# A change to a kernel

A Trainium2 kernel in raw Bass. Each change is traced through the code before it is run; then its result is given, and at the end why.

## The inputs

The reference program's inputs, by name, type and shape:

~~~text
L0_attn_x: float32 [2, 2048, 256]
L0_attn_Wq: float32 [256, 256]
L0_attn_bq: float32 [256]
L0_attn_Wk: float32 [256, 256]
L0_attn_bk: float32 [256]
L0_attn_Wv: float32 [256, 256]
L0_attn_bv: float32 [256]
L0_attn_Wo: float32 [256, 256]
L0_attn_bo: float32 [256]
L0_ffn_w1: float32 [8, 256, 128]
L0_ffn_b1: float32 [8, 128]
L0_ffn_w2: float32 [8, 128, 256]
L0_ffn_b2: float32 [8, 256]
L0_ffn_centroids: float32 [8, 256]
L0_ffn_w_route: float32 [8, 256]
L0_c: float32 [2, 256]
L0_wmod: float32 [256, 1536]
~~~

## The kernel

This version passes the check below. Parts that the changes do not touch are left out, as marked.

~~~python
import math
import concourse.bass as bass
from concourse import mybir
from contextlib import ExitStack
F32 = mybir.dt.float32
F32R = mybir.dt.float32r
ALU = mybir.AluOpType
ACT = mybir.ActivationFunctionType
AXX = mybir.AxisListType.X
P = 128
LN_EPS = 1e-5
DEN_EPS = 1e-6
NORM_EPS2 = 1e-24
GATE_MIN = 0.25
class Unit:
    def __init__(self, it, h, n_units, per_batch):
        self.it, self.h, self.n_units, self.per_batch = it, h, n_units, per_batch
    def plus(self, d):
        k = self.h + d
        return Unit(self.it + k // 2 if k // 2 else self.it, k % 2, self.n_units, self.per_batch)
    def __bool__(self):
        return not isinstance(self.it, int) or 0 <= 2 * self.it + self.h < self.n_units
    def nth(self, i):
        return isinstance(self.it, int) and 2 * self.it + self.h == i
    def count(self, n=1, c=0):
        return self.it * (2 * n) + (self.h * n + c)
    def tile(self, t):
        return self.it * 4 + (2 * self.h + t)
    def batch(self):
        return self.it // (self.per_batch // 2)
def wait(eng, sem, value):
    if isinstance(value, int) and value <= 0:
# ... lines 33 to 39 stand in the diff
    NE, _, HID = w1.shape
    NC = E // P
    NT = S // P
    NU = NT // 2
    UPB = NU // B
    D = 16
    NH = E // D
    assert NC == 2 and HID == P and NE == 8 and B == 2 and UPB % 2 == 0 and NU >= 8
    NP = NE // 2
    ctx = ExitStack()
    with ctx:
        def sb(name, shape, dt=F32):
            return ctx.enter_context(nc.sbuf_tensor(name, shape, dt))
        def sem(name):
            return ctx.enter_context(nc.semaphore(name))
        def unit(u):
            return Unit(u // 2, u % 2, NU, UPB)
        def pipeline(eng, step, start, loop_from, loop_to, stop=NU):
            for u in range(start, loop_from):
                step(unit(u))
            with eng.Fori(loop_from // 2, loop_to // 2) as it:
                for h in range(2):
                    step(Unit(it, h, NU, UPB))
            for u in range(loop_to, stop):
                step(unit(u))
        x_sb = sb("x_sb", [P, NT, E])
        q_sb = sb("q_sb", [P, NT, E])
        ident = sb("ident", [P, P])
        ones_r = sb("ones_r", [P, P], F32R)
        ones_f = ones_r[:, :].bitcast(F32)
# ... lines 70 to 75 left out
        c_den = sb("c_den", [P, NC, B])
        c_rec = sb("c_rec", [P, NC, B])
        c_silu = sb("c_silu", [P, NC, B])
# ... lines 79 to 82 left out
        mod_col = sb("mod_col", [P, 4, B])
        mod_row = sb("mod_row", [P, B, 4, E])
# ... lines 85 to 87 left out
        wqkv_raw = q_sb[:, 0:NC * 3, :].rearrange("p (c k) e -> p c (k e)", c=NC)
        m_hi = sb("m_hi", [P, B, NC, E], F32R)
        m_lo = sb("m_lo", [P, B, NC, E], F32R)
        qz_hi = sb("qz_hi", [P, NC, E], F32R)
        qz_lo = sb("qz_lo", [P, NC, E], F32R)
        hid = sb("hid", [P, 2, 2, 2 * P])
        hid_g = sb("hid_g", [P, 2, 2, 2 * P])
# ... lines 95 to 114 stand in the diff
        w_hi = sb("w_hi", [P, 2 * NE, E], F32R)
# ... lines 116 to 125 stand in the diff
        stats = sb("stats", [P, 2, 2, 6])
        mv = sb("mv", [P, 2, 2, 2])
# ... lines 128 to 133 left out
        tr_hi = sb("tr_hi", [P, 2, NC, 2 * P], F32R)
        tr_lo = sb("tr_lo", [P, 2, NC, 2 * P], F32R)
        e_sb = sb("e_sb", [P, 2, 2 * E])
        sel_f = e_sb[:, :, :].rearrange("p t (e q) -> p (t e) q", q=P)
        k_sb = sb("k_sb", [P, 2, 2, E])
# ... lines 139 to 145 stand in the diff
        den = sb("den", [P, 2, NH])
        den_e = sb("den_e", [P, 2, NH])
# ... lines 148 to 156 left out
        g_exp = sb("g_exp", [P, 2, NE])
        g_sel = sb("g_sel", [P, 2, NE])
# ... lines 159 to 165 stand in the diff
        d_c = sem("d_c"); d_wmod = [sem(f"d_wmod{k}") for k in range(3)]; d_qkv = sem("d_qkv"); d_wo = sem("d_wo")
        d_w = sem("d_w"); d_small = sem("d_small")
        x_in = [sem(f"x_in{h}") for h in range(2)]
        y_out = [sem(f"y_out{h}") for h in range(2)]
        const_step = sem("const_step"); const_ready = sem("const_ready")
        c_exp_ready = sem("c_exp_ready"); silu_step = sem("silu_step"); c_rep_ready = sem("c_rep_ready")
# ... lines 172 to 181 stand in the diff
        a_qk = sem("a_qk"); a_v = sem("a_v"); a_exp = sem("a_exp"); a_vs = sem("a_vs"); a_neg = sem("a_neg")
        a_fm = sem("a_fm"); a_ks = sem("a_ks"); a_kst = sem("a_kst"); a_kv = sem("a_kv"); a_acc = sem("a_acc")
        acc_zero = sem("acc_zero")
        f_ksum = sem("f_ksum"); f_ksrow = sem("f_ksrow"); f_step = sem("f_step"); f_kvm = sem("f_kvm")
        f_m = sem("f_m"); f_m_read = sem("f_m_read"); f_ready = sem("f_ready")
        o_prod = sem("o_prod"); o_den = sem("o_den"); o_z = sem("o_z"); o_qz = sem("o_qz"); o_tp = sem("o_tp")
        o_hi = sem("o_hi"); o_lo = sem("o_lo"); o_y = sem("o_y"); o_x1 = sem("o_x1")
        e_st = sem("e_st"); e_stats = sem("e_stats"); e_rstd = sem("e_rstd"); e_xc = sem("e_xc")
        e_h = sem("e_h"); e_sq = sem("e_sq"); e_n2 = sem("e_n2"); e_rn = sem("e_rn")
        e_tp = sem("e_tp"); e_hi = sem("e_hi"); e_lo = sem("e_lo")
        e_route = sem("e_route"); e_lgs = sem("e_lgs"); e_lgT = sem("e_lgT"); e_gstep = sem("e_gstep")
        e_shift = sem("e_shift"); e_gexp = sem("e_gexp"); e_gnat = sem("e_gnat"); e_gTp = sem("e_gTp")
        e_gT = sem("e_gT")
        e_f1 = sem("e_f1"); e_gb = sem("e_gb"); e_gelu = sem("e_gelu"); e_mul = sem("e_mul")
        e_hhi = sem("e_hhi"); e_hlo = sem("e_hlo"); e_f2 = sem("e_f2"); e_yg = sem("e_yg"); e_y = sem("e_y")
        met_v = sem("met_v"); met_g = sem("met_g"); met_t = sem("met_t")
        def wait_alone(eng, met, on, value):
            wait(eng, on, value)
            if not isinstance(value, int):
                eng.sem_inc(met, 1)
        block = ctx.enter_context(nc.Block())
        @block.sync
        def _(sp):
            def load_x(it, h):
                t = it * 4 + 2 * h
                wait(sp, x_in[h], it * 16)
                sp.dma_start(x_sb[:, bass.ds(t, 2), :], x_tiles[:, bass.ds(t, 2), :]).then_inc(x_in[h], 16)
# ... lines 209 to 215 stand in the diff
            for to, of in small:
                sp.dma_start(to, of).then_inc(d_small, 16)
# ... lines 218 to 227 left out
            def store(u):
                wait(sp, e_y, u.count(1, 1))
                sp.dma_start(out_tiles[:, bass.ds(u.tile(0), 2), :],
                             x_sb[:, bass.ds(u.tile(0), 2), :]).then_inc(y_out[u.h], 16)
            pipeline(sp, store, 0, 2, NU - 2)
# ... lines 233 to 235 left out
        def _(pool):
            gp = nc.gpsimd
            gp.memset(ident[:, :], 0.0).then_inc(const_step, 1)
            gp.memset(sel_f[:, :, :], 0.0).then_inc(const_step, 1)
            gp.memset(head_mask[:, :], 1.0).then_inc(const_step, 1)
# ... lines 241 to 253 left out
            gp.affine_select(out=heads, in_=heads, compare_op=ALU.is_ge, fill=0.0,
                             base=D - 1, pattern=[[D, P // D], [0, D]], channel_multiplier=-1)\
              .then_inc(const_ready, 1)
            gp.memset(k_sum[:, :, :], 0.0).then_inc(a_kst, 1)
            def rstd_a(u):
                h = u.h
                wait(pool, a_stats, u.count(1, 1))
                wait(pool, a_xn, u.count(1, -1))
                gp.tensor_tensor(rstd[:, h, :], var_eps[:, h, :], minus_half[:, 0:2], ALU.pow).then_inc(a_pow, 1)
                wait(pool, a_pow, u.count(1, 1))
                gp.tensor_tensor(neg_mr[:, h, :], neg_mean[:, h, :], rstd[:, h, :], ALU.mult).then_inc(a_rstd, 1)
            def split_lo(u):
# ... lines 266 to 268 left out
                gp.tensor_tensor(tr_lo[:, h, :, :], tr_f[:, h, :, :], tr_hi[:, h, :, :].bitcast(F32), ALU.subtract)\
                  .then_inc(a_lo, 1)
            def add_ksum(u):
                b = u.batch()
                for t in range(2):
                    wait(pool, a_fm, u.count(2, t + 1))
# ... lines 275 to 280 stand in the diff
                if u.plus(1):
# ... lines 282 to 287 stand in the diff
            split_lo(u0)
            def make_prod(u):
                if u.nth(0):
                    pool.wait_ge(f_ksrow, 1)
                if u.nth(5):
                    pool.wait_ge(f_ksrow, B)
                wait_alone(pool, met_g, o_z, u.count(1, 0))
                gp.tensor_tensor(prod[:, :, :], q_sb[:, bass.ds(u.tile(0), 2), :],
                                 ksum_row[:, bass.ds(u.batch(), 1), :].to_broadcast([P, 2, E]),
                                 ALU.mult).then_inc(o_prod, 1)
            def make_qz(u):
                wait(pool, o_z, u.count(1, 1))
                wait_alone(pool, met_g, o_tp, u.count(1, 0))
                q4 = q_sb[:, bass.ds(u.tile(0), 2), :].rearrange("p t (h d) -> p (t h) d", d=D)
                n4 = qz[:, :, :].rearrange("p t (h d) -> p (t h) d", d=D)
                z4 = z[:, :, :].rearrange("p t (h o) -> p (t h) o", o=1).to_broadcast([P, 2 * NH, D])
                gp.tensor_tensor(n4, q4, z4, ALU.mult).then_inc(o_qz, 1)
            def rstd_e(u):
                wait(pool, e_stats, u.count(1, 1))
                wait(pool, e_h, u.count(1, -1))
                if u.nth(0):
                    pool.wait_ge(a_xn, NU)
                gp.tensor_tensor(rstd[:, u.h, :], var_eps[:, u.h, :], minus_half[:, 0:2], ALU.pow)\
                  .then_inc(e_rstd, 1)
            def norm_e(u):
                wait(pool, e_n2, u.count(1, 1))
                wait(pool, e_gnat, u.count(1, -1))
                gp.tensor_tensor(h_rn[:, u.h, :], h_n2c[:, u.h, :], minus_half[:, 0:2], ALU.pow)\
                  .then_inc(e_rn, 1)
            def lo_e(u, p):
                s = p % 2
                wait(pool, e_hhi, u.count(NP, p + 1))
                wait(pool, e_f2, u.count(NP, p - 1))
                gp.tensor_tensor(hid_lo[:, s, :, :], hid_g[:, s, :, :], hid_hi[:, s, :, :].bitcast(F32),
                                 ALU.subtract).then_inc(e_hlo, 1)
            def exp_gates(u):
                wait_alone(pool, met_g, e_shift, u.count(1, 1))
                gp.tensor_tensor(g_exp[:, :, :].rearrange("p t e -> p (t e)"), euler[:, :],
                                 shifted[:, :, :].rearrange("p t e -> p (t e)"), ALU.pow).then_inc(e_gexp, 1)
            def add_experts(u):
                wait_alone(pool, met_g, e_yg, u.count(1, 1))
                xt = x_sb[:, bass.ds(u.tile(0), 2), :]
                gp.tensor_tensor(xt, xt, y_g[:, :, :], ALU.add).then_inc(e_y, 1)
            def step_e(u):
                if u.plus(4):
                    make_prod(u.plus(4))
                if u.plus(1):
                    norm_e(u.plus(1))
                if u:
                    lo_e(u, 0)
                if u.plus(-1):
                    add_experts(u.plus(-1))
                if u:
# ... lines 341 to 350 stand in the diff
                    rstd_e(u.plus(3))
            pipeline(gp, step_a, 0, 2, NU - 4, NU - 2)
            make_prod(u0)
            step_a(unit(NU - 2))
            make_qz(u0)
            make_prod(unit(1))
            make_qz(unit(1))
            step_a(unit(NU - 1))
            add_ksum(unit(NU - 1))
            rstd_e(u0)
# ... lines 361 to 367 stand in the diff
            ac = nc.scalar
            wmod_chunks = wmod.rearrange("(c p) n -> p c n", p=P)
# ... lines 370 to 374 left out
            ac.activation(c_exp[:, :, :], c_sb[:, :, :], ACT.Exp, scale=-1.0).then_inc(c_exp_ready, 1)
            def normalise(u):
                wait(act, a_rstd, u.count(1, 1))
                wait(act, a_tp, u.count(1, -1))
                for t in range(2):
                    last = ac.activation(nat[:, u.h, t, :], x_sb[:, u.tile(t), :], ACT.Identity,
                                         bias=neg_mr[:, u.h, t:t + 1], scale=rstd[:, u.h, t:t + 1])
                last.then_inc(a_xn, 1)
# ... lines 383 to 391 left out
            def negative_part(u, t):
                wait(act, a_qk, u.count(2, t + 1))
                if u.nth(0):
                    act.wait_ge(sel_ready, 1)
                ac.activation(e_sb[:, t, :], bank[2 + t][:, :], ACT.Relu, scale=-1.0).then_inc(a_neg, 1)
            def exp_qk(u, t):
                wait(act, a_neg, u.count(2, t + 1))
                ac.activation(e_sb[:, t, :], e_sb[:, t, :], ACT.Exp, scale=-1.0).then_inc(a_exp, 1)
# ... lines 400 to 419 left out
            def hi_o(u):
                wait(act, o_tp, u.count(1, 1))
                wait(act, o_y, u.count(2, 0))
                ac.activation(qz_hi[:, :, :].rearrange("p c n -> p (c n)"), bank[0][:, :], ACT.Copy).then_inc(o_hi, 1)
            def square(u):
                wait(act, e_h, u.count(1, 1))
                wait(act, e_n2, u.count(1, -1))
                for t in range(2):
                    wait(act, e_sq, u.count(2, t))
                    ac.activation(sq[:, :], nat[:, u.h, t, :], ACT.Square,
                                  accum_out=h_n2[:, u.h, t:t + 1]).then_inc(e_sq, 1)
            def hi_e(u):
                wait(act, e_tp, u.count(1, 1))
                wait(act, e_f1, u.count(NP, -NP))
                ac.activation(tr_hi[:, u.h, :, :].rearrange("p c n -> p (c n)"), bank[0][:, :], ACT.Copy)\
# ... lines 435 to 445 stand in the diff
                wait(act, e_mul, u.count(NP, p - 1))
                for j in range(2):
                    e = 2 * p + j
                    last = ac.activation(hid[:, s, j, :], bank[2 + s][:, 2 * P * j:2 * P * (j + 1)], ACT.Gelu,
                                         bias=b1_sb[:, e:e + 1])
                last.then_inc(e_gelu, 1)
            def hi_hid(u, p):
# ... lines 453 to 455 left out
                ac.activation(hid_hi[:, s, :, :].rearrange("p j n -> p (j n)"),
                              hid_g[:, s, :, :].rearrange("p j n -> p (j n)"), ACT.Copy).then_inc(e_hhi, 1)
            def step_e(u):
                n = u.plus(1)
                if u:
                    gelu(u, 0)
                if u.plus(3):
                    hi_o(u.plus(3))
                if u:
                    hi_hid(u, 0)
                if n:
                    keep_logits(n)
                if u:
                    gelu(u, 1)
                    hi_hid(u, 1)
                    gelu(u, 2)
                    hi_hid(u, 2)
                if u.plus(2):
                    square(u.plus(2))
                if u:
                    gelu(u, 3)
                if u.plus(2):
                    hi_e(u.plus(2))
                if u:
                    hi_hid(u, 3)
                if n:
                    keep_gates(n)
# ... lines 483 to 487 left out
        def _(pe):
            te = nc.tensor
            def mm3(out_ap, l_hi, l_lo, r_hi, r_lo, start, stop):
                te.matmul(out_ap, l_hi, r_hi, start=start, stop=False)
                te.matmul(out_ap, l_hi, r_lo, start=False, stop=False)
                return te.matmul(out_ap, l_lo, r_hi, start=False, stop=stop)
# ... lines 494 to 500 left out
            def tp_a(u):
                wait(pe, a_xn, u.count(1, 1))
                wait(pe, a_hf, u.count(1, -1))
                transposes(nat[:, u.h, :, :], bank[u.h]).then_inc(a_tp, 1)
            def qk(u, t):
# ... lines 506 to 508 left out
                tok = slice(t * P, (t + 1) * P)
# ... lines 510 to 515 left out
            def v(u):
                h = u.h
                wait(pe, a_vs, u.count(1, -1))
                for t in range(2):
                    tok = slice(t * P, (t + 1) * P)
# ... lines 521 to 524 left out
            def kv(u):
# ... lines 526 to 529 left out
                if u.nth(0):
                    pe.wait_ge(modrow_step, MODROW_STEPS * B)
                for c in range(NC):
                    f = slice(c * P, (c + 1) * P)
                    for t in range(2):
                        last = te.matmul(bank[6 + h][:, f], v_sb[:, h, t, f], k_sb[:, h, t, f],
# ... lines 536 to 545 left out
            u0 = unit(0)
            pe.wait_ge(const_ready, 1)
            tp_a(u0)
            pe.wait_ge(d_wmod[0], 16)
            pe.wait_ge(c_rep_ready, 1)
            for k in range(4):
# ... lines 552 to 558 stand in the diff
                    pe.wait_ge(d_wmod[1 + k], 16)
                    for c in range(NC):
                        last = te.matmul(bank[6 + k][:, :], c_rep[:, c, b, :],
# ... lines 562 to 569 left out
            pipeline(te, step_a, 1, 2, NU - 4, NU - 3)
            def sum_k(b, to):
                pe.wait_ge(a_kst, 2 * UPB * (b + 1) + 1)
                te.matmul(to, ones_f, k_sum[:, b, :], start=True, stop=True).then_inc(f_ksum, 1)
            def make_m(b, to):
                pe.wait_ge(f_kvm, b + 1)
# ... lines 576 to 584 stand in the diff
            make_m(0, bank[1])
            def tp_o(u):
# ... lines 587 to 590 left out
            def attend(u, t):
                b = u.batch()
# ... lines 593 to 602 stand in the diff
                if u.plus(1):
                    wait(pe, o_x1, u.count(1, 2))
                transposes(nat[:, u.h, :, :], bank[0]).then_inc(e_tp, 1)
            def route(u):
                h = u.h
# ... lines 608 to 626 stand in the diff
                wait(pe, e_gelu, u.count(NP, p - 1))
                for j in range(2):
                    e = 2 * p + j
                    to = bank[2 + s][:, 2 * P * j:2 * P * (j + 1)]
                    for c in range(NC):
                        last = mm3(to, w1_hi[:, c, e, :], w1_lo[:, c, e, :], tr_hi[:, h, c, :], tr_lo[:, h, c, :],
                                   c == 0, c == NC - 1)
                last.then_inc(e_f1, 1)
            def spread_gates(u, p):
                s = p % 2
                if p == 0:
                    wait(pe, e_gT, u.count(1, 1))
                wait(pe, e_mul, u.count(NP, p - 1))
                for j in range(2):
                    last = te.matmul(bank[4 + s][:, 2 * P * j:2 * P * (j + 1)], sel[:, 2 * p + j, :], gT[:, u.h, :],
                                     start=True, stop=True)
                last.then_inc(e_gb, 1)
# ... lines 644 to 657 stand in the diff
                                   w2_lo[:, e, :], False, p == NP - 1 and j == 1)
                last.then_inc(e_f2, 1)
            def step_e(u):
                n = u.plus(1)
                if u:
                    first(u, 0)
                    spread_gates(u, 0)
                if u.plus(3):
                    tp_o(u.plus(3))
                if n:
                    route(n)
                if u.plus(-1):
                    second(u.plus(-1), 3)
                if u:
                    first(u, 1)
                    spread_gates(u, 1)
                if n:
                    tp_logits(n)
                if u:
                    second(u, 0)
                if u.plus(3):
                    attend(u.plus(3), 0)
                if u:
                    first(u, 2)
                    spread_gates(u, 2)
                    second(u, 1)
                if u.plus(3):
                    attend(u.plus(3), 1)
                if u:
                    first(u, 3)
                    spread_gates(u, 3)
                if u.plus(2):
                    tp_e(u.plus(2))
                if u:
                    second(u, 2)
                if n:
                    tp_gates(n)
            pe.wait_ge(f_m_read, 1)
            step_a(unit(NU - 2))
            tp_o(u0)
            step_a(unit(NU - 1))
            pe.wait_ge(f_ready, 1)
# ... lines 700 to 726 stand in the diff
                x_ready()
                for t in range(2):
                    last = ve.bn_stats(stats[:, h, t, :], x_sb[:, u.tile(t), :])
# ... lines 730 to 736 left out
                ve.tensor_scalar(neg_mean[:, h, :], mv[:, h, :, 0], -1.0, None, ALU.mult)
                ve.tensor_scalar(var_eps[:, h, :], mv[:, h, :, 1], LN_EPS, None, ALU.add).then_inc(done, 1)
            def stats_a(u):
                stats_of(u, lambda: dve.wait_ge(x_in[u.h], (u.it + 1) * 16), a_st, a_stats, a_rstd)
            u0 = unit(0)
            stats_a(u0)
            dve.wait_ge(c_exp_ready, 1)
            ve.tensor_scalar(c_den[:, :, :], c_exp[:, :, :], 1.0, None, ALU.add).then_inc(silu_step, 1)
# ... lines 745 to 747 left out
            TT(c_silu[:, :, :], c_sb[:, :, :], c_rec[:, :, :], ALU.mult).then_inc(silu_step, 1)
            dve.wait_ge(silu_step, 3)
            for c in range(NC):
                last = ve.tensor_copy(c_rep[:, c, :, :],
                                      c_silu[:, c, :].rearrange("p (b o) -> p b o", o=1).to_broadcast([P, B, P]))
# ... lines 753 to 756 left out
            for c in range(NC):
                dve.wait_ge(qkv_step, c + 1)
                last = TT(wqkv_lo[:, c, :], wqkv_raw[:, c, :], wqkv_hi[:, c, :].bitcast(F32), ALU.subtract)
            last.then_inc(qkv_ready, 1)
            dve.wait_ge(d_small, 16 * N_SMALL)
            dve.wait_ge(zero_rows, 1)
            ve.tensor_copy(bqk_t[32:33, :], bqk_raw[32:33, :]).then_inc(bqk_step, 1)
# ... lines 764 to 773 stand in the diff
                ga, sb_ = (bank[6][:, k * E:(k + 1) * E] for k in range(2))
                cb, gb = (bank[7][:, k * E:(k + 1) * E] for k in range(2))
                ve.tensor_copy(mod_row[:, b, 1, :], sb_)
                ve.tensor_scalar(mod_row[:, b, 2, :], cb, 1.0, None, ALU.add)
                for i, (k, src) in enumerate(((0, ga), (3, gb))):
                    n = MODROW_STEPS * b + 4 * i
                    wait(dve, modrow_step, n)
                    ve.tensor_scalar(gate_sign[:, :], src, 0.0, 2.0, ALU.is_ge, ALU.mult).then_inc(modrow_step, 1)
                    wait(dve, modrow_step, n + 1)
                    ve.scalar_tensor_tensor(gate_abs[:, :], gate_sign[:, :], -1.0, src, ALU.add, ALU.mult)\
                        .then_inc(modrow_step, 1)
                    wait(dve, modrow_step, n + 2)
                    ve.tensor_scalar(gate_size[:, :], gate_abs[:, :], GATE_MIN, None, ALU.max)\
                        .then_inc(modrow_step, 1)
# ... lines 788 to 811 stand in the diff
                wait(dve, a_v, u.count(1, -1))
                ve.tensor_copy(tr_hi[:, h, :, :], tr_f[:, h, :, :]).then_inc(a_hi, 1)
            def feature_map(u, t):
# ... lines 815 to 819 left out
                ve.scalar_tensor_tensor(q_sb[:, u.tile(t), :], bank[2 + t][:, 0:E], 1.0, e_sb[:, t, 0:E],
                                        ALU.add, ALU.max)
                ve.scalar_tensor_tensor(k_sb[:, h, t, :], bank[2 + t][:, E:2 * E], 1.0, e_sb[:, t, E:2 * E],
                                        ALU.add, ALU.max).then_inc(a_fm, 1)
            def add_kv(u):
                b = u.batch()
# ... lines 826 to 828 left out
                TT(acc, acc, bank[6 + u.h][:, 0:E], ALU.add).then_inc(a_acc, 1)
            def split_weights(u):
# ... lines 831 to 833 left out
                src = w_raw[:, bass.ds(i, 1), :]
                hi = w_hi[:, bass.ds(i, 1), :]
                ve.tensor_copy(hi, src).then_inc(w_hi_done, 1)
                wait(dve, w_hi_done, u.count(1, 1))
                TT(w_lo[:, bass.ds(i, 1), :], src, hi.bitcast(F32), ALU.subtract).then_inc(w_ready, 1)
            def step_a(u):
                if u.plus(-2):
                    add_kv(u.plus(-2))
# ... lines 842 to 851 stand in the diff
                feature_map(u, 1)
                if u.plus(3):
                    stats_a(u.plus(3))
            dve.wait_ge(const_ready, 1)
            ve.tensor_copy(sel[:, :, :], sel_f[:, :, :]).then_inc(sel_ready, 1)
            split_a(u0)
            stats_a(unit(2))
# ... lines 859 to 862 left out
            pipeline(ve, step_a, 1, 2, NU - 4, NU - 3)
            def mask_kv(b, sums):
                dve.wait_ge(f_ksum, b + 1)
                ve.tensor_copy(ksum_row[:, b, :], sums).then_inc(f_ksrow, 1)
                dve.wait_ge(f_ksrow, b + 1)
                dve.wait_ge(a_acc, UPB * (b + 1))
                wait(dve, f_m, b)
                for c in range(NC):
                    last = ve.scalar_tensor_tensor(kv_b[:, c, :], ksum_row[:, b, c * P:(c + 1) * P],
                                                   bv_sb[:, c:c + 1], kv_acc[:, b, c, :], ALU.mult, ALU.add)
                last.then_inc(f_step, 1)
                dve.wait_ge(f_step, 2 * b + 1)
                for c in range(NC):
                    last = TT(kv_m[:, c, :], kv_b[:, c, :], head_mask[:, :], ALU.mult)
                last.then_inc(f_kvm, 1)
            def split_m(b, product):
                dve.wait_ge(f_m, b + 1)
                for c in range(NC):
                    last = TT(m_f[:, c, :], product[:, c * E:(c + 1) * E], mod_row[:, b, 0, :], ALU.mult)
                last.then_inc(f_m_read, 1)
                dve.wait_ge(f_m_read, b + 1)
                ve.tensor_copy(m_hi[:, b, :, :], m_f[:, :, :]).then_inc(f_step, 1)
                dve.wait_ge(f_step, 2 * b + 2)
                TT(m_lo[:, b, :, :], m_f[:, :, :], m_hi[:, b, :, :].bitcast(F32), ALU.subtract)\
                    .then_inc(f_ready, 1)
            def denominators(u):
                wait(dve, o_prod, u.count(1, 1))
                wait(dve, o_qz, u.count(1, 0))
                ve.tensor_reduce(den[:, :, :].rearrange("p t h -> p (t h)"),
                                 prod[:, :, :].rearrange("p t (h d) -> p (t h) d", d=D),
                                 axis=AXX, op=ALU.add).then_inc(o_den, 1)
                wait(dve, o_den, u.count(2, 1))
                ve.tensor_scalar(den_e[:, :, :], den[:, :, :], DEN_EPS, None, ALU.add).then_inc(o_den, 1)
                wait(dve, o_den, u.count(2, 2))
                ve.reciprocal(z[:, :, :], den_e[:, :, :]).then_inc(o_z, 1)
            def lo_o(u):
                wait(dve, o_hi, u.count(1, 1))
                TT(qz_lo[:, :, :].rearrange("p c n -> p (c n)"), bank[0][:, :],
# ... lines 901 to 906 stand in the diff
                def x_ready():
                    if u.nth(0):
# ... lines 909 to 911 left out
            def modulate_e(u):
                h, b = u.h, u.batch()
                if u.nth(0):
# ... lines 915 to 919 left out
                for t in range(2):
                    ve.scalar_tensor_tensor(xc[:, t, :], x_sb[:, u.tile(t), :], mv[:, h, t, 0:1],
                                            mod_row[:, b, 2, :], ALU.subtract, ALU.mult).then_inc(e_xc, 1)
# ... lines 923 to 927 left out
            def clip_norm(u):
                wait(dve, e_sq, u.count(2, 2))
                wait(dve, e_rn, u.count(1, -1))
                ve.tensor_scalar(h_n2c[:, u.h, :], h_n2[:, u.h, :], NORM_EPS2, None, ALU.max).then_inc(e_n2, 1)
            def lo_e(u):
                h = u.h
                wait(dve, e_hi, u.count(1, 1))
                TT(tr_lo[:, h, :, :].rearrange("p c n -> p (c n)"), bank[0][:, :],
                   tr_hi[:, h, :, :].rearrange("p c n -> p (c n)").bitcast(F32), ALU.subtract).then_inc(e_lo, 1)
            def gate(u, p):
# ... lines 938 to 941 left out
                TT(hid_g[:, s, :, :].rearrange("p j n -> p (j n)"), hid[:, s, :, :].rearrange("p j n -> p (j n)"),
                   bank[4 + s][:, :], ALU.mult).then_inc(e_mul, 1)
            G = 8
            def gates_a(u):
# ... lines 946 to 948 left out
                TT(cosw[:, :, :], lg[:, :, 0:NE],
                   cent_rn[:, :].rearrange("p (o e) -> p o e", o=1).to_broadcast([P, 2, NE]), ALU.mult)\
                    .then_inc(e_gstep, 1)
                wait(dve, e_gstep, u.count(G, 1))
                for t in range(2):
                    last = ve.scalar_tensor_tensor(logit[:, t, :], cosw[:, t, :], h_rn[:, u.h, t:t + 1],
                                                   lg[:, t, NE:2 * NE], ALU.mult, ALU.add)
                last.then_inc(e_gstep, 1)
                wait_alone(dve, met_v, e_gstep, u.count(G, 2))
                for t in range(2):
                    last = ve.max(top[:, t, :], logit[:, t, :])
                last.then_inc(e_gstep, 1)
                wait(dve, e_gstep, u.count(G, 3))
                TT(shifted[:, :, :], logit[:, :, :], top[:, :, 0:1].to_broadcast([P, 2, NE]), ALU.subtract)\
                    .then_inc(e_shift, 1)
                TT(chosen[:, :, :], logit[:, :, :], top[:, :, 1:2].to_broadcast([P, 2, NE]), ALU.is_ge)\
                    .then_inc(e_gstep, 1)
            def gates_b(u):
                wait(dve, e_gstep, u.count(G, 4))
                wait(dve, e_gexp, u.count(1, 1))
                TT(g_sel[:, :, :], g_exp[:, :, :], chosen[:, :, :], ALU.mult).then_inc(e_gstep, 1)
                wait(dve, e_gstep, u.count(G, 5))
                ve.tensor_reduce(g_sum[:, :], g_sel[:, :, :], axis=AXX, op=ALU.add).then_inc(e_gstep, 1)
                wait(dve, e_gstep, u.count(G, 6))
                ve.reciprocal(g_rec[:, :], g_sum[:, :]).then_inc(e_gstep, 1)
# ... lines 974 to 983 stand in the diff
                wait(dve, e_f2, u.count(NP, NP))
                wait(dve, e_y, u.count(1, 0))
                for t in range(2):
                    last = TT(y_g[:, t, :], bank[6 + t][:, 0:E], mod_row[:, b, 3, :], ALU.mult)
                last.then_inc(e_yg, 1)
            def step_e(u):
                n = u.plus(1)
                if n:
                    clip_norm(n)
                if u:
                    gate(u, 0)
                if u.plus(3):
                    lo_o(u.plus(3))
                if u.plus(-1):
                    scale_experts(u.plus(-1))
                if u.plus(4):
                    denominators(u.plus(4))
                if u:
                    gate(u, 1)
                if n:
                    gates_a(n)
                if u.plus(2):
                    modulate_e(u.plus(2))
                if u:
                    gate(u, 2)
                if u.plus(3):
                    add_attention(u.plus(3))
                if n:
                    gates_b(n)
                if u:
                    gate(u, 3)
                if u.plus(2):
                    lo_e(u.plus(2))
# ... lines 1017 to 1022 stand in the diff
            step_a(unit(NU - 2))
            lo_o(u0)
            denominators(unit(1))
            step_a(unit(NU - 1))
            add_attention(u0)
# ... lines 1028 to 1040 stand in the diff
    import concourse.bacc as bacc
    from concourse.bass_utils import run_bass_kernel_spmd
    a = {k.replace("L0_", ""): np.asarray(v) for k, v in inputs.items()}
    B, S, E = a["attn_x"].shape
    route = np.concatenate([a["ffn_centroids"].T, a["ffn_w_route"].T], axis=1)
    given = {
        "x": a["attn_x"].reshape(B * S, E),
        "wqkvT": np.concatenate([a["attn_Wq"].T, a["attn_Wk"].T, a["attn_Wv"].T], axis=1),
        "rows": np.concatenate([a["attn_bq"], a["attn_bk"], a["attn_bo"]]).reshape(1, 3 * E),
# ... lines 1050 to 1053 left out
        "b2": np.concatenate([a["ffn_b2"], a["ffn_b2"]]),
# ... lines 1055 to 1067 left out
~~~

## The check

Each version is built for the chip and then run in the instruction-level simulator with its race detector on. The run must end, and the outputs must be finite and agree with the reference within bounds. A version can fail by a data race, a semaphore race, a deadlock, NaN or inf, wrong values, a read of memory that it has not written, or a refusal by the build. The simulator fills memory that was never written with NaN and refuses most reads of bytes that still belong to an earlier tile.

## Change 1, to the kernel above

~~~diff
--- before.py
+++ after.py
@@ -33,7 +33,7 @@
         return
     eng.wait_ge(sem, value)
 MODROW_STEPS = 8
-N_SMALL = 4
+N_SMALL = 5
 def adaln_block(nc, x, wqkvT, rows, cols, woT, w1, w2, b2, cT, wmod, out):
     S, E = x.shape
     B = cT.shape[1]
@@ -95,20 +95,19 @@
         hid_hi = sb("hid_hi", [P, 2, 2, 2 * P], F32R)
         hid_lo = sb("hid_lo", [P, 2, 2, 2 * P], F32R)
         before = [m[:, :, :, :].rearrange("p s j n -> p (s j n)") for m in (hid, hid_g, hid_hi)]
-        rows_raw, b2_raw = before[0][0:33, 0:3 * E], before[0][0:2 * NE, 3 * E:4 * E]
+        rows_raw, b2_raw = before[0][0:33, 0:3 * E], before[0][0:48, 3 * E:4 * E]
         bqk_raw, bo_raw = rows_raw[:, 0:2 * E], rows_raw[:, 2 * E:3 * E]
-        bo_g = before[1][0:33, 0:2 * E].rearrange("p (b e) -> p b e", b=B)
         c_rep = before[1][:, 2 * E:4 * E].rearrange("p (c b n) -> p c b n", c=NC, b=B)
         bqk_t = before[2][0:33, 0:2 * E]
-        bo_t = before[2][0:33, 2 * E:4 * E].rearrange("p (b e) -> p b e", b=B)
-        gate_sign, gate_abs, gate_size = (q_sb[:, 10 + i, :] for i in range(3))
+        b2_t = before[2][0:48, 2 * E:3 * E]
+        gate_sign, gate_abs, gate_size, bo_sb = (q_sb[:, 10 + i, :] for i in range(4))
         bqk_r = sb("bqk_r", [P, 2 * E], F32R)
         cols_sb = sb("cols_sb", [P, NC * 2 * NE + NC + NE])
         route_raw = cols_sb[:, 0:NC * 2 * NE].rearrange("p (c n) -> p c n", c=NC)
         bv_sb = cols_sb[:, NC * 2 * NE:NC * 2 * NE + NC]
         b1_sb = cols_sb[:, NC * 2 * NE + NC:]
         wo_sb = sb("wo_sb", [P, NC, E])
-        bo_r = sb("bo_r", [P, B, E], F32R)
+        ga_bo = sb("ga_bo", [P, B, E])
         w_raw = q_sb[:, NT - 2 * NE:NT, :]
         w1_raw = w_raw[:, 0:NE, :].rearrange("p (c g) (k j) -> p c (g k) j", c=NC, k=E // HID)
         w2_raw = w_raw[:, NE:2 * NE, :]
@@ -116,10 +115,9 @@
         w_lo = sb("w_lo", [P, 2 * NE, E], F32R)
         w1_hi, w1_lo = (m[:, 0:NE, :].rearrange("p (c g) (k j) -> p c (g k) j", c=NC, k=E // HID) for m in (w_hi, w_lo))
         w2_hi, w2_lo = (m[:, NE:2 * NE, :] for m in (w_hi, w_lo))
-        b2_hi = sb("b2_hi", [P, E], F32R)
-        b2_lo = sb("b2_lo", [P, E], F32R)
-        route_hi = sb("route_hi", [P, NC, 2 * NE], F32R)
-        route_lo = sb("route_lo", [P, NC, 2 * NE], F32R)
+        b2_r = sb("b2_r", [P, E], F32R)
+        route_r = sb("route_r", [P, NC, 4 * NE], F32R)
+        fold = sb("fold", [4 * NE, 2 * NE])
         cent_sq = sb("cent_sq", [P, NC, NE])
         cent_n2 = sb("cent_n2", [P, NE])
         cent_rn = sb("cent_rn", [P, NE])
@@ -139,7 +137,7 @@
         xc, y_g = k_sb[:, 0, :, :], k_sb[:, 1, :, :]
         v_sb = sb("v_sb", [P, 2, 2, E])
         sq = v_sb[:, 0, 0, :]
-        lg_t = v_sb[0:2 * NE, 1, 0, :]
+        lg_t = v_sb[0:4 * NE, 1, 0, :]
         k_sum = sb("k_sum", [P, B, E])
         kv_acc = sb("kv_acc", [P, B, NC, P])
         ksum_row = sb("ksum_row", [P, B, E])
@@ -159,7 +157,7 @@
         g_sum = sb("g_sum", [P, 2])
         g_rec = sb("g_rec", [P, 2])
         g_f = sb("g_f", [P, 2, NE])
-        g_hilo = sb("g_hilo", [P, 2, 2 * NE], F32R)
+        g_hilo = sb("g_hilo", [P, 2, 2, 4 * NE], F32R)
         gT = sb("gT", [P, 2, 2 * P], F32R)
         bank = [ctx.enter_context(nc.psum_tensor(f"bank{i}", [P, 512], F32)) for i in range(8)]
         chunks = "p (c n) -> p c n"
@@ -172,10 +170,11 @@
         modcol_done = sem("modcol_done"); modcol_ready = sem("modcol_ready")
         modrow_done = sem("modrow_done"); modrow_step = sem("modrow_step")
         qkv_step = sem("qkv_step"); qkv_ready = sem("qkv_ready")
-        zero_rows = sem("zero_rows"); sel_ready = sem("sel_ready"); cent_done = sem("cent_done"); cent_n2_ready = sem("cent_n2_ready")
+        zero_rows = sem("zero_rows"); sel_ready = sem("sel_ready"); ones_ready = sem("ones_ready"); cent_done = sem("cent_done"); cent_n2_ready = sem("cent_n2_ready")
         cent_ready = sem("cent_ready")
         w_hi_done = sem("w_hi_done"); w_ready = sem("w_ready")
         small_step = sem("small_step")
+        bo_ready = sem("bo_ready"); ga_bo_ready = sem("ga_bo_ready"); a_bo = sem("a_bo")
         small_ready = sem("small_ready"); bqk_step = sem("bqk_step"); bqk_ready = sem("bqk_ready")
         a_st = sem("a_st"); a_stats = sem("a_stats"); a_pow = sem("a_pow"); a_rstd = sem("a_rstd")
         a_xn = sem("a_xn"); a_tp = sem("a_tp"); a_hf = sem("a_hf"); a_hi = sem("a_hi"); a_lo = sem("a_lo")
@@ -209,7 +208,7 @@
             x_tiles = x.rearrange("(t p) e -> p t e", p=P)
             out_tiles = out.rearrange("(t p) e -> p t e", p=P)
             small = [(rows_raw[0:1, :], rows), (rows_raw[32:33, :], rows), (cols_sb[:, :], cols),
-                     (b2_raw, b2)]
+                     (b2_raw[0:2 * NE, :], b2), (b2_raw[32:32 + 2 * NE, :], b2)]
             assert len(small) == N_SMALL
             load_x(0, 0)
             sp.dma_start(wqkv_raw[:, :, :], wqkvT.rearrange("(c p) n -> p c n", p=P)).then_inc(d_qkv, 16)
@@ -275,6 +274,11 @@
                     wait_alone(pool, met_g, a_kst, u.count(2, t + 1))
                     add = gp.tensor_tensor(k_sum[:, b, :], k_sum[:, b, :], k_sb[:, u.h, t, :], ALU.add)
                     add.then_inc(a_kst, 1)
+            def add_bo(u):
+                wait_alone(pool, met_g, a_xn, u.count(1, 1))
+                xt = x_sb[:, bass.ds(u.tile(0), 2), :]
+                gp.tensor_tensor(xt, xt, ga_bo[:, bass.ds(u.batch(), 1), :].to_broadcast([P, 2, E]), ALU.add)\
+                  .then_inc(a_bo, 1)
             def step_a(u):
                 if u.plus(2):
                     rstd_a(u.plus(2))
@@ -282,6 +286,10 @@
                     split_lo(u.plus(1))
                 if u.plus(-1):
                     add_ksum(u.plus(-1))
+                if u.nth(2):
+                    pool.wait_ge(ga_bo_ready, B)
+                if u.plus(-2):
+                    add_bo(u.plus(-2))
             u0 = unit(0)
             rstd_a(u0)
             rstd_a(u0.plus(1))
@@ -341,10 +349,10 @@
                     lo_e(u, 1)
                 if u.plus(1):
                     exp_gates(u.plus(1))
+                if u:
+                    lo_e(u, 2)
                 if u.plus(4):
                     make_qz(u.plus(4))
-                if u:
-                    lo_e(u, 2)
                 if u:
                     lo_e(u, 3)
                 if u.plus(3):
@@ -361,7 +369,10 @@
             step_e(unit(-2))
             pool.wait_ge(cent_n2_ready, 1)
             gp.tensor_tensor(cent_rn[:, :], cent_n2[:, :], minus_half[:, :], ALU.pow).then_inc(cent_ready, 1)
-            pipeline(gp, step_e, -1, 2, NU - 4)
+            step_e(unit(-1))
+            add_bo(unit(NU - 2))
+            add_bo(unit(NU - 1))
+            pipeline(gp, step_e, 0, 2, NU - 4)
             add_experts(unit(NU - 1))
         @block.scalar
         def _(act):
@@ -435,11 +446,11 @@
                   .then_inc(e_hi, 1)
             def keep_logits(u):
                 wait(act, e_route, u.count(1, 1))
-                ac.activation(lg_t[:, :], bank[1][0:2 * NE, 0:2 * P], ACT.Copy).then_inc(e_lgs, 1)
+                ac.activation(lg_t[:, :], bank[1][0:4 * NE, 0:2 * P], ACT.Copy).then_inc(e_lgs, 1)
             def keep_gates(u):
                 wait(act, e_gTp, u.count(1, 1))
                 wait(act, e_gb, u.count(NP, -NP))
-                ac.activation(gT[0:2 * NE, u.h, :], bank[1][0:2 * NE, 0:2 * P], ACT.Copy).then_inc(e_gT, 1)
+                ac.activation(gT[0:8 * NE, u.h, :], bank[1][0:8 * NE, 0:2 * P], ACT.Copy).then_inc(e_gT, 1)
             def gelu(u, p):
                 s = p % 2
                 wait(act, e_f1, u.count(NP, p + 1))
@@ -552,7 +563,9 @@
                 for c in range(NC):
                     last = te.matmul(bank[5][:, k * B:(k + 1) * B], wmod_sb[:, c, k * P:(k + 1) * P],
                                      c_silu[:, c, :], start=(c == 0), stop=(c == NC - 1))
-            last.then_inc(modcol_done, 1)
+            pe.wait_ge(d_small, 16 * N_SMALL)
+            pe.wait_ge(ones_ready, 1)
+            te.matmul(bank[5][:, E:2 * E], ones_f[0:1, :], bo_raw[0:1, :], start=True, stop=True).then_inc(modcol_done, 1)
             def mod_rows(b):
                 wait(pe, modrow_step, MODROW_STEPS * b)
                 for k in range(2):
@@ -576,9 +589,14 @@
                 for c in range(NC):
                     last = te.matmul(to[:, c * E:(c + 1) * E], kv_m[:, c, :], wo_sb[:, c, :], start=True, stop=True)
                 last.then_inc(f_m, 1)
+            pe.wait_ge(small_ready, 1)
             pe.wait_ge(a_hf, NU - 3)
             sum_k(0, bank[0][:, 0:E])
+            for c in range(NC):
+                last = te.matmul(bank[0][:, E:E + NE], ones_f, cent_sq[:, c, :], start=(c == 0), stop=(c == NC - 1))
+            last.then_inc(cent_done, 1)
             pe.wait_ge(f_ksrow, 1)
+            pe.wait_ge(cent_n2_ready, 1)
             step_a(unit(NU - 3))
             pe.wait_ge(d_wo, 16)
             pe.wait_ge(a_hf, NU - 2)
@@ -593,10 +611,9 @@
                 wait(pe, o_lo, u.count(1, 1))
                 tok = slice(t * P, (t + 1) * P)
                 to = bank[0][:, t * E:(t + 1) * E]
-                te.matmul(to, ones_r[:, :], bo_r[:, b, :], start=True, stop=False)
                 for c in range(NC):
                     last = mm3(to, qz_hi[:, c, tok], qz_lo[:, c, tok], m_hi[:, b, c, :], m_lo[:, b, c, :],
-                               False, c == NC - 1)
+                               c == 0, c == NC - 1)
                 last.then_inc(o_y, 1)
             def tp_e(u):
                 wait(pe, e_h, u.count(1, 1))
@@ -608,19 +625,20 @@
                 wait(pe, e_lo, u.count(1, 1))
                 wait(pe, e_gT, u.count(1, 0))
                 for c in range(NC):
-                    last = mm3(bank[1][0:2 * NE, 0:2 * P], route_hi[:, c, :], route_lo[:, c, :],
-                               tr_hi[:, h, c, :], tr_lo[:, h, c, :], c == 0, c == NC - 1)
+                    for k, part in enumerate((tr_hi, tr_lo)):
+                        last = te.matmul(bank[1][0:4 * NE, 0:2 * P], route_r[:, c, :], part[:, h, c, :],
+                                         start=(c == 0 and k == 0), stop=(c == NC - 1 and k == 1))
                 last.then_inc(e_route, 1)
             def tp_logits(u):
                 wait_alone(pe, met_t, e_lgs, u.count(1, 1))
                 for t in range(2):
-                    last = te.transpose(bank[1][:, t * 2 * NE:(t + 1) * 2 * NE], lg_t[:, t * P:(t + 1) * P],
-                                        ident[0:2 * NE, 0:2 * NE])
+                    last = te.matmul(bank[1][:, t * 2 * NE:(t + 1) * 2 * NE], lg_t[:, t * P:(t + 1) * P],
+                                     fold[:, :], start=True, stop=True)
                 last.then_inc(e_lgT, 1)
             def tp_gates(u):
                 wait(pe, e_gnat, u.count(1, 1))
                 for t in range(2):
-                    last = te.transpose(bank[1][0:2 * NE, t * P:(t + 1) * P], g_hilo[:, t, :].bitcast(F32), ident[:, :])
+                    last = te.transpose(bank[1][0:8 * NE, t * P:(t + 1) * P], g_hilo[:, t, :, :].rearrange("p d k -> p (d k)").bitcast(F32), ident[:, :])
                 last.then_inc(e_gTp, 1)
             def first(u, p):
                 h, s = u.h, p % 2
@@ -644,14 +662,15 @@
             def second(u, p):
                 s = p % 2
                 wait(pe, e_hlo, u.count(NP, p + 1))
+                if u.nth(0) and p == 0:
+                    pe.wait_ge(f_ready, B)
                 if p == 0:
                     wait(pe, e_yg, u.count(1, 0))
                 for t in range(2):
                     tok = slice(t * P, (t + 1) * P)
                     to = bank[6 + t][:, 0:E]
                     if p == 0:
-                        te.matmul(to, gT[:, u.h, tok], b2_hi[:, :], start=True, stop=False)
-                        te.matmul(to, gT[:, u.h, tok], b2_lo[:, :], start=False, stop=False)
+                        te.matmul(to, gT[:, u.h, tok], b2_r[:, :], start=True, stop=False)
                     for j in range(2):
                         e = 2 * p + j
                         last = mm3(to, hid_hi[:, s, j, tok], hid_lo[:, s, j, tok], w2_hi[:, e, :],
@@ -700,27 +719,21 @@
             attend(u0, 0)
             attend(u0, 1)
             kv(unit(NU - 1))
-            sum_k(1, bank[2][:, 0:E])
-            pe.wait_ge(small_ready, 1)
-            for c in range(NC):
-                last = te.matmul(bank[3][:, 0:NE], ones_f, cent_sq[:, c, :], start=(c == 0), stop=(c == NC - 1))
-            last.then_inc(cent_done, 1)
+            sum_k(1, bank[5][:, 0:E])
             step_e(unit(-2))
-            make_m(1, bank[4])
+            step_e(unit(-1))
+            make_m(1, bank[7])
             pe.wait_ge(w_ready, NU)
-            step_e(unit(-1))
-            pe.wait_ge(f_ready, B)
-            pe.wait_ge(cent_n2_ready, 1)
             pipeline(te, step_e, 0, 2, NU - 4)
             second(unit(NU - 1), 3)
         @block.vector
         def _(dve):
             ve = nc.vector
             TT = ve.tensor_tensor
-            for rows in (bqk_r[:, :], bo_r[:, :, :], b2_hi[:, :], b2_lo[:, :], gT[:, :, :]):
+            for rows in (bqk_r[:, :], b2_r[:, :], gT[:, :, :], g_hilo[:, :, :, :]):
                 last = ve.memset(rows.bitcast(F32), 0.0)
             last.then_inc(zero_rows, 1)
-            ve.memset(ones_r[:, :].bitcast(F32), 1.0)
+            ve.memset(ones_r[:, :].bitcast(F32), 1.0).then_inc(ones_ready, 1)
             ve.memset(kv_acc[:, :, :, :], 0.0).then_inc(acc_zero, 1)
             def stats_of(u, x_ready, st, done, pooled):
                 h = u.h
@@ -764,10 +777,21 @@
             ve.tensor_copy(bqk_r[0:1, :], bqk_raw[0:1, :])
             dve.wait_ge(bqk_step, 1)
             TT(bqk_r[32:33, :], bqk_raw[32:33, :], bqk_t[32:33, :].bitcast(F32), ALU.subtract).then_inc(bqk_ready, 1)
+            n = 2 * NE
+            ve.tensor_copy(route_r[:, :, 0:n], route_raw)
+            ve.tensor_copy(b2_r[0:n, :], b2_raw[0:n, :])
+            ve.tensor_copy(b2_t[32:32 + n, :], b2_raw[32:32 + n, :]).then_inc(small_step, 1)
+            dve.wait_ge(small_step, 1)
+            TT(route_r[:, :, n:2 * n], route_raw, route_r[:, :, 0:n].bitcast(F32), ALU.subtract)
+            TT(b2_r[32:32 + n, :], b2_raw[32:32 + n, :], b2_t[32:32 + n, :].bitcast(F32), ALU.subtract)
+            TT(cent_sq[:, :, :], route_raw[:, :, 0:NE], route_raw[:, :, 0:NE], ALU.mult)
+            dve.wait_ge(const_ready, 1)
+            TT(fold[:, :], ident[0:2 * n, 0:n], ident[0:2 * n, n:2 * n], ALU.add).then_inc(small_ready, 1)
             dve.wait_ge(modcol_done, 1)
             mc = bank[5][:, 0:4 * B].rearrange("p (k b) -> p k b", b=B)
             ve.tensor_copy(mod_col[:, 0:2, :], mc[:, 0:2, :])
             ve.tensor_scalar(mod_col[:, 2:4, :], mc[:, 2:4, :], 1.0, None, ALU.add).then_inc(modcol_ready, 1)
+            ve.tensor_copy(bo_sb, bank[5][:, E:2 * E]).then_inc(bo_ready, 1)
             stats_a(u0.plus(1))
             def mod_rows(b):
                 dve.wait_ge(modrow_done, b + 1)
@@ -788,24 +812,9 @@
                     wait(dve, modrow_step, n + 3)
                     ve.scalar_tensor_tensor(mod_row[:, b, k, :], gate_sign[:, :], -1.0, gate_size[:, :],
                                             ALU.add, ALU.mult).then_inc(modrow_step, 1)
-            def split_bo():
-                dve.wait_ge(modrow_step, MODROW_STEPS * B)
-                for row in (0, 32):
-                    for b in range(B):
-                        last = TT(bo_g[row:row + 1, b, :], bo_raw[row:row + 1, :], mod_row[row:row + 1, b, 0, :],
-                                  ALU.mult)
-                last.then_inc(small_step, 1)
-                ve.tensor_copy(b2_hi[0:2 * NE, :], b2_raw)
-                ve.tensor_copy(route_hi[:, :, :], route_raw).then_inc(small_step, 1)
-            def split_small():
-                dve.wait_ge(small_step, 2)
-                ve.tensor_copy(bo_t[32:33, :, :], bo_g[32:33, :, :]).then_inc(small_step, 1)
-                ve.tensor_copy(bo_r[0:1, :, :], bo_g[0:1, :, :])
-                TT(b2_lo[0:2 * NE, :], b2_raw, b2_hi[0:2 * NE, :].bitcast(F32), ALU.subtract)
-                TT(route_lo[:, :, :], route_raw, route_hi[:, :, :].bitcast(F32), ALU.subtract)
-                dve.wait_ge(small_step, 3)
-                TT(bo_r[32:33, :, :], bo_g[32:33, :, :], bo_t[32:33, :, :].bitcast(F32), ALU.subtract)
-                TT(cent_sq[:, :, :], route_raw[:, :, 0:NE], route_raw[:, :, 0:NE], ALU.mult).then_inc(small_ready, 1)
+                dve.wait_ge(bo_ready, 1)
+                dve.wait_ge(modrow_step, MODROW_STEPS * (b + 1))
+                TT(ga_bo[:, b, :], bo_sb, mod_row[:, b, 0, :], ALU.mult).then_inc(ga_bo_ready, 1)
             def split_a(u):
                 h = u.h
                 wait(dve, a_hf, u.count(1, 1))
@@ -842,10 +851,6 @@
                 split_weights(u)
                 if u.plus(1):
                     split_a(u.plus(1))
-                if u.nth(NU - 4):
-                    split_bo()
-                if u.nth(NU - 3):
-                    split_small()
                 if u.nth(NU - 1):
                     dve.wait_ge(w_ready, NU)
                 feature_map(u, 0)
@@ -901,6 +906,10 @@
                    qz_hi[:, :, :].rearrange("p c n -> p (c n)").bitcast(F32), ALU.subtract).then_inc(o_lo, 1)
             def add_attention(u):
                 wait(dve, o_y, u.count(2, 2))
+                if u.nth(0):
+                    dve.wait_ge(a_bo, NU - 2)
+                if u.nth(NU - 2):
+                    dve.wait_ge(a_bo, NU)
                 xt = x_sb[:, bass.ds(u.tile(0), 2), :]
                 TT(xt, xt, bank[0][:, :].rearrange("p (t e) -> p t e", t=2), ALU.add).then_inc(o_x1, 1)
             def stats_e(u):
@@ -974,10 +983,12 @@
                 wait(dve, e_gstep, u.count(G, 7))
                 wait(dve, e_gTp, u.count(1, 0))
                 rec = g_rec[:, :].rearrange("p (t o) -> p t o", o=1).to_broadcast([P, 2, NE])
+                rec2 = g_rec[:, :].rearrange("p (t d o) -> p t d o", d=1, o=1).to_broadcast([P, 2, 2, NE])
+                two = [m[:, :, :].rearrange("p t (d e) -> p t d e", d=1).to_broadcast([P, 2, 2, NE]) for m in (g_sel, g_f)]
                 TT(g_f[:, :, :], g_sel[:, :, :], rec, ALU.mult)
-                TT(g_hilo[:, :, 0:NE], g_sel[:, :, :], rec, ALU.mult).then_inc(e_gstep, 1)
+                TT(g_hilo[:, :, :, 0:NE], two[0], rec2, ALU.mult).then_inc(e_gstep, 1)
                 wait(dve, e_gstep, u.count(G, 8))
-                TT(g_hilo[:, :, NE:2 * NE].bitcast(F32), g_f[:, :, :], g_hilo[:, :, 0:NE].bitcast(F32), ALU.subtract)\
+                TT(g_hilo[:, :, :, NE:2 * NE].bitcast(F32), two[1], g_hilo[:, :, :, 0:NE].bitcast(F32), ALU.subtract)\
                     .then_inc(e_gnat, 1)
             def scale_experts(u):
                 b = u.batch()
@@ -1017,6 +1028,8 @@
                 if u.plus(3):
                     stats_e(u.plus(3))
             mask_kv(0, bank[0][:, 0:E])
+            dve.wait_ge(cent_done, 1)
+            ve.tensor_scalar(cent_n2[:, :], bank[0][:, E:E + NE], NORM_EPS2, None, ALU.max).then_inc(cent_n2_ready, 1)
             step_a(unit(NU - 3))
             split_m(0, bank[1])
             denominators(u0)
@@ -1028,13 +1041,12 @@
             add_kv(unit(NU - 2))
             add_kv(unit(NU - 1))
             stats_e(u0)
-            mask_kv(1, bank[2][:, 0:E])
-            dve.wait_ge(cent_done, 1)
-            ve.tensor_scalar(cent_n2[:, :], bank[3][:, 0:NE], NORM_EPS2, None, ALU.max).then_inc(cent_n2_ready, 1)
             step_e(unit(-2))
-            split_m(1, bank[4])
+            mask_kv(1, bank[5][:, 0:E])
             dve.wait_ge(cent_ready, 1)
-            pipeline(ve, step_e, -1, 2, NU - 4)
+            step_e(unit(-1))
+            split_m(1, bank[7])
+            pipeline(ve, step_e, 0, 2, NU - 4)
             scale_experts(unit(NU - 1))
 def kernel(**inputs):
     import numpy as np
~~~

### Trace

1. Hunks in order.
- `N_SMALL` 5. `b2_raw`/`b2_t` have 48 rows; `bo_sb` is `q_sb` tile 13; `bo_g`/`bo_t` go.
- `bo_r` becomes `ga_bo`; `b2_r`, `route_r`, `fold` replace the hi/lo pairs; `lg_t` has 32 rows; `g_hilo` is [P,2,2,32].
- Semaphores `ones_ready`, `bo_ready`, `ga_bo_ready`, `a_bo`; a fifth small DMA.
- Pool: `add_bo`, its wait, `lo_e(u, 2)` before `make_qz`, tail `add_bo` calls.
- ACT: `keep_logits` 32 rows, `keep_gates` 64 rows.
- PE: bo broadcast into bank 5; cent sum into bank 0; no ones term in `attend`; `route`, `tp_logits`, `tp_gates`, `second` reshaped; `sum_k(1)` to bank 5, `make_m(1)` to bank 7.
- DVE: early small splits, `bo_sb`, `ga_bo`, `a_bo` waits, doubled gates, `cent_n2` earlier, `mask_kv(1)`/`split_m(1)` moved.

2. Small loads and splits. Five DMAs give 80, which is what `16 * N_SMALL` asks. `b2_raw` rows 0..15 and 32..47 are each loaded before `dve.wait_ge(d_small, ...)`. `b2_t[32:48]` is written and `small_step` 1 is waited on before the subtraction, whose inputs both start at partition 32. `b2_r` is zeroed before `zero_rows`. `fold` reads `ident` after `const_ready`, and PE already needs `const_ready` before the modcol matmuls, so no new cycle appears.

3. Space: `bo_r` 2048 and `b2` 2048 go; `b2_r` 1024, `ga_bo` 2048, `fold` 64 and 384 more for `g_hilo` come. The total falls.

4. bo broadcast. `ones_f[0:1, :]` (K=1, M=128) by `bo_raw[0:1, :]` gives bo on 128 partitions in bank 5 columns 256..511. `ones_ready` and `d_small` cover the operands. The start flag clears bits, not data, and the modcol groups are complete. DVE reads after `modcol_done`. `bo_ready` guards `bo_sb`; `modrow_step` 8(b+1) guards `mod_row[:, b, 0, :]`. Tile 13 is next printed as written by `feature_map` of unit 6, on the same engine and later. Where `wmod_sb` lies is left out, so nothing is concluded from it.

5. Routing. `route_r` gives rows 0..15 hi·x and rows 16..31 lo·x, accumulated over c and both parts, with one start and one stop. `fold` has ones at (j,j) and (16+j,j), so the fp32 product is the sum of both: right logits, including the lo·lo term.

6. Gates. Transposed `g_hilo` rows: 0..7 hi, 8..15 lo, 16..31 zero, 32..47 the copy, 48..63 zero. `b2_r` holds b2 hi at 0..15 and lo at 32..47, so one matmul gives both terms. Zeros come from the memset. Would `spread_gates` count the copy twice? Only if `sel` is nonzero on rows 32..47; the lines that build `sel_f` are left out, after a memset to 0. The operands `two` and `rec2` have three free dims, equal shapes [P,2,2,8].

7. `add_bo`'s wait. `if u.nth(2)` in Pool `step_a`: the pipeline starts 0,1, loops from 2. In the loop `it` is a register, and `nth` returns False. So `ga_bo_ready` is never waited on. Is the read of `ga_bo` then unordered? `add_bo(0)` runs in trip u=2 after `add_ksum(1)`, which waits `a_fm` up to 4. DVE's `feature_map(1, 1)` issues that. `mod_rows` must run before DVE's loop, since `kv` of unit 0 waits `modrow_step` 16 and `add_kv(0)` sits in the first loop trip; the only place is ahead of `pipeline(ve, step_a, 1, ...)`. The VectorE queue is strict FIFO, so `a_fm` 4 follows both `ga_bo` writes. Closed by the `a_fm` wait.

8. `add_attention`. Unit 0 waits `a_bo` NU-2; Pool has reached that by `step_a(NU-1)`, whose waits do not need later DVE work. `u.nth(NU-2)` occurs at `step_e(NU-5)`, in the loop, so that wait is missing as well. Yet `denominators(u.plus(4))` earlier in that DVE step waits `o_prod` of NU-1, from a Pool `make_prod` after both tail `add_bo` calls. Each Q7 core is in order and completion needs all eight, so x is ordered. The `a_xn` wait covers the ACT read of x, and the statistics precede it.

9. Pool reorder. `lo_e(u, 2)` needs `hi_hid(u,2)`, `gate(u,2)`, and `second(u,0)`. None needs `o_qz` of u+4, which the next step's `tp_o` uses. No cycle.

10. End of phase A. `sum_k(1, bank[5])` follows `kv(NU-1)`. `make_m(1, bank[7])` waits `f_kvm` 2, after `mask_kv(1)` read bank 5 and `add_kv(NU-1)` read bank 7. `second(0, 0)` waits `f_ready` 2, so bank 7 is free. `step_e(-1)` on PE needs DVE's `step_e(-2)` and `step_e(-1)`; DVE's wait on `cent_ready` needs Pool's `step_e(-2)`, which does not need `mask_kv(1)`. No cycle.

11. Cent sum. PE: `sum_k(0, bank[0][:, 0:E])` increments `f_ksum`, then at once two `te.matmul(bank[0][:, E:E + NE], ones_f, cent_sq...)`, and only then `pe.wait_ge(f_ksrow, 1)`. DVE in `mask_kv(0, bank[0][:, 0:E])`: `dve.wait_ge(f_ksum, 1)`, then `tensor_copy(ksum_row[:, 0, :], sums)`. Does anything order that copy and the cent matmuls? `f_ksum` is raised by the matmul before them; `cent_done` is waited on only after `mask_kv(0)`; `f_ksrow` only after the matmuls. Nothing orders them. Both touch bank 0 on all 128 partitions: TensorE writes columns 256..263 while VectorE may read 0..255. The Trainium skill's PSUM page says collisions go by bank and quadrant, disjoint columns included, with no stall by the hardware. The earlier form had the cent sum in bank 3 and the sums in bank 2.

12. Is the order restored by time? The cent matmuls follow directly behind the signalling matmul, and the copy starts on that same signal, so the two fall in the same stretch. Byte ranges are disjoint, so values alone would not show it.

13. Weighing. The two dead `nth` waits close through `a_fm` and `o_prod`. The remaining fault is the unordered TensorE write and VectorE read in bank 0. It is forecast as a PSUM bank conflict; the doubt is whether the detector judges by bank or by bytes.

Verdict before the run: it fails with a data race (chance of passing: 37 in 100).

### Result

The version failed with a data race.

~~~text
PsumBankConflict: PSUM bank conflict (core 0): DVE READ(bank0) and the earlier PE WRITE(bank0) both use PSUM bank 0, partitions 0-31, and nothing orders them: the earlier instruction is PE instruction #462 and engine DVE is only synchronized with PE instructions through #460.
Prior Instruction I-1668 :  PE Matmult out=[dt.float32@bank0_set+256:[[512, 128], [1, 8]]] in=[dt.float32@cent_sq_set+8:[[16, 128], [1, 8]], dt.float32@ones_r_set:[[128, 128], [1, 128]]] start_tensor_calc=False stop_tensor_calc=True tile_size=(128, 128) tile_position=(0, 0)  update:S[cent_done]++1
Current Instruction I-3573 : DVE TensorCopy wait:S[f_ksum]>=1 out=[dt.float32@ksum_row_set:[[512, 128], [1, 256]]] in=[dt.float32@bank0_set:[[512, 128], [1, 256]]]  update:S[f_ksrow]++1
~~~

## Trying a fix

Step 11 found it: PE #462 is the second `cent_sq` matmul, `bank0_set+256`; `TensorCopy` waits only `f_ksum`, hence PE through #460. In bank 0 the cent matmuls and the copy need an order, for instance the cent matmuls after the copy. Placing them behind the existing `f_ksrow` wait supplies that, with no new semaphore or bank.

~~~diff
--- before.py
+++ after.py
@@ -593,8 +593,8 @@
             pe.wait_ge(a_hf, NU - 3)
             sum_k(0, bank[0][:, 0:E])
+            pe.wait_ge(f_ksrow, 1)
             for c in range(NC):
                 last = te.matmul(bank[0][:, E:E + NE], ones_f, cent_sq[:, c, :], start=(c == 0), stop=(c == NC - 1))
             last.then_inc(cent_done, 1)
-            pe.wait_ge(f_ksrow, 1)
             pe.wait_ge(cent_n2_ready, 1)
             step_a(unit(NU - 3))
~~~

`f_ksrow` rises when the copy completes, so both cent matmuls write bank 0 after that read, and VectorE reads their sum only after `cent_done`. `mask_kv(0)` needs nothing from the cent matmuls, so no cycle forms. Counts and space stay unchanged. The remaining risk is a fault hidden later: the two dead `nth` waits around `add_bo`, the zero rows of `sel`, or the order of bank 5 and bank 7 at the end of phase A. Chance of passing: 80 in 100.

The patched version passed the check.

The pass confirms that ordering the copy before the cent matmuls clears the conflict, and that no second fault stopped the check; the patched version was not run on a chip. The patch cures the fault. It only orders the cent matmuls after the copy, and keeps the rest of the change. In place of the patch, moving `dve.wait_ge(cent_done, 1)` ahead of `mask_kv(0, bank[0][:, 0:E])` would also order the pair; that was not run.

## Why change 1 failed

The rule that decides is the PSUM rule of the Trainium skill: two engines on one bank and quadrant must be ordered, disjoint columns included. Before the change `pe.wait_ge(f_ksrow, 1)` directly followed `sum_k(0, bank[0][:, 0:E])`, so PE wrote bank 0 again only after the copy.

A chip would be harmed if the accesses overlap in time: the skill reports `PSUM_COLLISION` and wrong read data for a TensorE write against a VectorE read. Whether they overlap in this kernel was not run.

The trace in hindsight. Step 11 decided it, with the right pair, bank and missing order; step 12's question of when the accesses meet does not matter to the ordering rule. Step 12's "values alone would not show it" does not hold on a chip: a read that collides mostly returns wrong data, though the byte ranges are disjoint.

Step 11's "The earlier form had the cent sum in bank 3 and the sums in bank 2" is true of the sums that the cent matmuls then followed, batch 1's `sum_k(1, bank[2][:, 0:E])`; batch 0's sums were already in bank 0.

The result settles step 13's doubt: for two engines in PSUM the detector judges by bank and quadrant, not bytes. The first run stopped before it could test steps 2 to 10 as a whole. The patched version passed with the dead `nth` waits of steps 7 and 8 still in place, so the check found no fault in them. Steps 4 and 6 touched left-out lines (`wmod_sb`, `sel_f`).

To carry over. When a matmul is added behind one whose semaphore releases a VectorE or ScalarE access to PSUM, check whether it writes the same PSUM bank and quadrant; disjoint columns do not make it safe, and the semaphore covers only matmuls up to its own.
